# A change to a kernel

A Trainium2 kernel in raw Bass. Each change is traced through the code before it is run; then its result is given, and at the end why.

## The inputs

The reference program's inputs, by name, type and shape:

~~~text
x: float32 [8, 256, 128]
ctx_1024: float32 [8, 64, 128]
L0_attn_W_Q: float32 [16, 64, 128]
L0_attn_W_K: float32 [16, 64, 128]
L0_attn_W_V: float32 [16, 64, 128]
L0_attn_W_O: float32 [16, 128, 64]
L0_xattn_Wq: float32 [128, 128]
L0_xattn_bq: float32 [128]
L0_xattn_Wk: float32 [128, 128]
L0_xattn_bk: float32 [128]
L0_xattn_Wv: float32 [128, 128]
L0_xattn_bv: float32 [128]
L0_xattn_Wo: float32 [128, 128]
L0_xattn_bo: float32 [128]
L0_ffn_router_w: float32 [128, 14]
L0_ffn_rms_w: float32 [14, 128]
L0_ffn_w1: float32 [14, 128, 256]
L0_ffn_w2: float32 [14, 256, 128]
L0_ffn_rms_w_s: float32 [2, 128]
L0_ffn_w1_s: float32 [2, 128, 256]
L0_ffn_w2_s: float32 [2, 256, 128]
L1_attn_W_q: float32 [512, 128]
L1_attn_W_k: float32 [512, 128]
L1_attn_W_v: float32 [128, 128]
L1_attn_W_alpha_w: float32 [512, 128]
L1_attn_W_alpha_b: float32 [512]
L1_attn_W_o: float32 [128, 128]
L1_xattn_Wq: float32 [128, 128]
L1_ffn_router_w: float32 [64, 128]
L1_ffn_e_bias: float32 [64]
L1_ffn_Wg: float32 [64, 128, 64]
L1_ffn_Wu: float32 [64, 128, 64]
L1_ffn_Wd: float32 [64, 64, 128]
L1_ffn_SWg: float32 [128, 128]
L1_ffn_SWu: float32 [128, 128]
L1_ffn_SWd: float32 [128, 128]
~~~

## The kernel

This version passes the check below. Parts that the changes do not touch are left out, as marked.

~~~python
import math
from contextlib import ExitStack
import numpy as np
import concourse.bass as bass
from concourse import mybir
from concourse.alu_op_type import AluOpType as ALU
ACT = mybir.ActivationFunctionType
AX = mybir.AxisListType
F32 = mybir.dt.float32
F32R = mybir.dt.float32r
I32 = mybir.dt.int32
U32 = mybir.dt.uint32
# ... lines 13 to 19 left out
NC_ = N // CH
# ... lines 21 to 25 left out
E1, I1, K1 = 64, 64, 8
# ... lines 27 to 33 left out
def decoder_program(nc, a, out):
# ... lines 35 to 40 left out
    COUNTS_ON = {
# ... lines 42 to 65 left out
        "tok_done": ("halves", 1),
# ... lines 67 to 84 left out
    def sem(name):
        name = COUNTS_ON[name][0] if name in COUNTS_ON else name
        if name not in sems:
            sems[name] = ctx.enter_context(nc.semaphore(name))
        return sems[name]
    def on(name, n):
        return COUNTS_ON[name][1] + n
    def sb(name, shape, dt=F32, scope=ctx):
        return scope.enter_context(nc.sbuf_tensor(name, shape, dt))
    with ctx:
# ... lines 95 to 125 left out
        wql = sb("wql", [128, 128], F32R)
        wrh = sb("wrh", [128, 128], F32R)
        wrl = sb("wrl", [128, 128], F32R)
        wr_in = sb("wr_in", [128, E0R])
        abias = sb("abias", [1, CH])
        abr = sb("abr", [128, CH], F32R)
        onesr = sb("onesr", [128, 128], F32R)
        wo1 = sb("wo1", [128, 128])
        wqe = sb("wqe", [128, 2, 128])
        KK = sb("KK", [128, B * SC])
        vE = sb("vE", [64, B, 128])
        wr1_in = sb("wr1_in", [128, E1])
        wr1h = sb("wr1h", [128, 128], F32R)
        wr1l = sb("wr1l", [128, 128], F32R)
        ebias = sb("ebias", [128, E1])
        wsh = sb("wsh", [128, 384])
# ... lines 142 to 148 stand in the diff
        wd_in = sb("wd_in", [128, 3 * CH + 128], F32, sw)
        wdh = sb("wdh", [128, 3 * CH + 128], F32R, sw)
        wdl = sb("wdl", [128, 3 * CH + 128], F32R, sw)
        pidx = sb("pidx", [128, 2, T], U32, sw)
        gAB = sb("gAB", [128, 2, T], F32, sw)
        keep = sb("keep", [128, 2 * T * 128], F32, sw)
        eqP = keep[:, :].rearrange("p (s t r) -> p s t r", s=2, t=T)
        R = H1 * S
        r0b = [keep[:, n * R:n * R + R] for n in range(2)]
        sa = ExitStack()
        Mh = sb("Mh", [128, H0 * 128], F32R, sa)
        Ml = sb("Ml", [128, H0 * 128], F32R, sa)
        NVh = sb("NVh", [128, H0 * 128], F32R, sa)
        NVl = sb("NVl", [128, H0 * 128], F32R, sa)
        xall = sb("xall", [128, (B + 1) * S], F32, sa)
        xh = [sb(f"xh{k}", [128, S], F32R, sa) for k in range(2)]
# ... lines 165 to 285 left out
        SCo = sb("SCo", [128, T, E1], F32, sf)
        SF = sb("SF", [128, T, E1], F32, sf)
        h1 = sb("h1", [128, T * 8, 4], F32, sf)
        l1 = sb("l1", [128, T * 8, 4], F32, sf)
        h2 = sb("h2", [128, T * 8, 2], F32, sf)
        l2 = sb("l2", [128, T * 8, 2], F32, sf)
        t2 = sb("t2", [128, T * 8, 2], F32, sf)
        h3 = sb("h3", [128, T * 8, 1], F32, sf)
        l3 = sb("l3", [128, T * 8, 1], F32, sf)
        t3 = sb("t3", [128, T * 8, 1], F32, sf)
        GS = sb("GS", [128, T, 12], F32, sf)
        F8 = sb("F8", [128, T, 8], F32, sf)
        FR = sb("FR", [128, T, 8], F32, sf)
        GR = sb("GR", [128, T, 12], F32, sf)
        gm = sb("gm", [128, T, 8], F32, sf)
        FM = sb("FM", [128, T, E1], F32, sf)
        FRP = sb("FRP", [128, T, E1], F32, sf)
        fs = sb("fs", [128, T], F32, sf)
        fi = sb("fi", [128, T], F32, sf)
        GI1 = sb("GI1", [128, T, 128], F32R, sf)
# ... lines 306 to 311 left out
        FU = sb("FU", [128, 2, CH], F32, sf)
        SG16 = sb("SG16", [128, 16, CH], F32, sf)
        U4 = sb("U4", [128, 4, CH], F32, sf)
        FH = sb("FH", [128, 4, CH], F32, sf)
        FHH = sb("FHH", [128, 4, CH], F32R, sf)
        FHL = sb("FHL", [128, 4, CH], F32R, sf)
        OT1 = U4[:, :, :].rearrange("p a c -> p (a c)")
        GW = [GI1[:, :, :].rearrange("p t d -> p (t d)").bitcast(F32), sb("GW", [128, N], F32, sf)]
        sf.close()
        SG = [SG16[:, k, :] for k in range(16)]
        SF2 = SF[:, :, :].rearrange("p t e -> p (t e)")
        UE = ([U4[:, k % 4, :] for k in range(8)] + [GW[1][:, k * CH:k * CH + CH] for k in range(4)]
              + [FU[:, k, :] for k in range(2)] + [SF2[:, k * CH:k * CH + CH] for k in range(2)])
        NEG = -3e38
        SLOT_TOK = bank(7)[:, 256:256 + NT]
        RANK, TOTAL = bank(6)[:, 0:E0R * T], bank(6)[:, 256:256 + E0R * T]
# ... lines 328 to 334 stand in the diff
        xrows = nc.dram_tensor("xrows", (N, 128), F32, kind="Internal").ap()
        yrows = nc.dram_tensor("yrows", (NT * 128, 128), F32, kind="Internal").ap()
        w3s = nc.dram_tensor("w3s", (E1 // 2, 128, 768), F32, kind="Internal").ap()
        block = ctx.enter_context(nc.Block())
        def piece(q):
            r, h = q // 2, q % 2
            return (h * 128, 128) if r == 0 else (256 + h * 256, 256)
        def scores(par, q):
            r, h = q // 2, q % 2
            c = (2 * par + r) * CH + h * (128 if r == 0 else 256)
            return PS[:, c:c + (128 if r == 0 else 256)]
        PTP = bank(4, CH, 2).rearrange("p (a c) -> p a c", a=2)[:, :, 0:384]
        UB, OB = bank(6), bank(7)
        def fold_bank(n):
            return bank(4 + n % 4)
        def bias(n, w):
            return brow[:, n * 128:n * 128 + 128].rearrange("p (o d) -> p o d", o=1).to_broadcast([128, w, 128])
        def cols(start, n):
            return slice(start, start + n) if isinstance(start, int) else ds(start, n)
# ... lines 354 to 362 left out
        def ln_stats(dve, n, c, src=None):
# ... lines 364 to 373 left out
            ln_shift(dve, turn(n, c), slice(4 * c, 4 * c + 4))
# ... lines 375 to 378 left out
        def ln_factors(pool, n, c):
            cc, k = slice(2 * c, 2 * c + 2) if n == 2 else slice(4 * c, 4 * c + 4), turn(n, c)
# ... lines 381 to 396 left out
        def ln_hi(act, n, c):
            act.wait_ge(sem("ln_T"), turn(n, c) + 1)
            act.activation(XTh[:, c * CH:c * CH + CH], ln_bank(n, c), ACT.Copy).then_inc(sem("ln_hi"), 1)
        def ln_lo(dve, n, c):
            dve.wait_ge(sem("ln_hi"), turn(n, c) + 1)
            dve.tensor_tensor(XTl[:, c * CH:c * CH + CH], ln_bank(n, c), XTh[:, c * CH:c * CH + CH].bitcast(F32),
                              ALU.subtract).then_inc(sem("ln_lo"), 1)
# ... lines 404 to 432 left out
        def _(sp):
# ... lines 434 to 444 left out
            for name, dst in (("wd", wd_in), ("abias", abias), ("wo1", wo1), ("wqe", wqe), ("wr1", wr1_in),
                              ("ebias", ebias), ("wsh", wsh)):
                sp.dma_start(dst[tuple([slice(None)] * len(dst.shape))], a[name]).then_inc(sem("l1_in"), 16)
# ... lines 448 to 491 left out
            for g in range(1, B):
# ... lines 493 to 496 left out
                sp.dma_start(Wb[g % 2][:, :].rearrange("p (h t) -> p h t", h=H1),
                             by_batch[g:g + 1, :, :].to_broadcast([128, H1, S])).then_inc(sem(f"decay_in{g % 2}"), 16)
# ... lines 499 to 501 left out
            def gates_in(j, s, half):
                for e in range(2):
                    cc = slice(half * 2 * CH, half * 2 * CH + 2 * CH)
                    sp.dma_start(GW[s][64 * e:64 * e + 64, cc],
                                 coef[cols(j * 2 + e, 1), cc].to_broadcast([64, 2 * CH])).then_inc(sem(f"gates_in{s}{half}"), 16)
# ... lines 507 to 529 left out
            with sp.Fori(2, E1 // 8 - 1) as i:
                for s in range(4):
                    next_gates(i * 4 + s, s, True)
            for s in range(4):
                next_gates(E1 // 2 - 4 + s, s, s < 2)
# ... lines 535 to 537 left out
            for r in range(2):
                sp.wait_ge(sem("last_rows"), on("last_rows", 2 * r + 2))
                tt = slice(T - 4 + 2 * r, T - 2 + 2 * r)
# ... lines 541 to 543 left out
        def _(pool):
# ... lines 545 to 569 left out
            def divide(g, k):
                slot, par = (k - 1) % 4, (k - 1) % 2
                pool.wait_ge(sem("rl_done"), g + 1)
                for r, w in ((0, 128), (1, 256)):
                    v = P[:, slot, 256 * r:256 * r + 2 * w].rearrange("p (h c) -> p h c", h=2)
                    f = rl[:, par, 2 * r:2 * r + 2].rearrange("p (h o) -> p h o", o=1).to_broadcast([128, 2, w])
                    last = pool.tensor_tensor(v, v, f, ALU.mult)
                last.then_inc(sem("norm_done"), 1)
            def split(i, m, raw, w):
                pool.wait_ge(sem(f"split_out{m % 2}"), i * SPLITS // 2 * 16 + m // 2 * 16)
                pool.tensor_tensor(WS[m % 2][:, 0:w], raw, ones[:, 0:1].to_broadcast([128, w]), ALU.mult).then_inc(sem("w_rounded"), 1)
            def split_rest(i, m, raw, w):
                pool.wait_ge(sem("w_rounded"), i * SPLITS + m + 1)
                pool.tensor_tensor(WS[m % 2][:, w:2 * w], raw, WS[m % 2][:, 0:w].bitcast(F32), ALU.subtract).then_inc(sem("split_done"), 1)
            def split_step(i, k):
# ... lines 585 to 592 left out
                elif r == 2:
                    pool.wait_ge(sem(f"split_out{m % 2}"), i * SPLITS // 2 * 16 + m // 2 * 16)
                    pool.tensor_tensor(WS[m % 2][:, 0:HID].bitcast(F32), WR[m % 2][:, 0:HID],
                                       rw[:, cols(i * 4 + q, 1)].to_broadcast([128, HID]), ALU.mult).then_inc(sem("w_rounded"), 1)
# ... lines 597 to 622 left out
            for c in range(NC_):
                cc = slice(c * CH, c * CH + CH)
                pool.wait_ge(sem("q_elu"), 2 * c + 2)
                pool.tensor_tensor(SQ[:, cc], Q[:, cc], Q[:, cc], ALU.mult).then_inc(sem("q_sq"), 1)
            for c in range(NC_):
                cc = slice(4 * c, 4 * c + 4)
# ... lines 629 to 638 left out
            pool.tensor_copy(iotaR[:, :, :], iota128[:, :].rearrange("p (r o) -> p r o", o=1).to_broadcast([128, 128, T])).then_inc(sem("route_consts"), 1)
# ... lines 640 to 647 left out
            def rows_back(b):
                for s, y in enumerate((GA, GB)):
# ... lines 650 to 664 left out
            for b in range(4):
                pool.tensor_copy(dsel[b][:, :, :], sel32[:, 8 * b:8 * b + 8].rearrange("p (h o) -> p h o", o=1)
                                 .to_broadcast([64, H1, 128])).then_inc(sem("dsel_done"), 1)
# ... lines 668 to 672 left out
                    ln_factors(pool, 3, (g - 5) // 2)
                d, f, r0 = dfb[g % 2], gb[g % 2], r0b[g % 2]
                for h in range(2):
                    pool.wait_ge(sem("sgn_done"), 2 * g + h + 1)
                    pool.wait_ge(sem("abs_done"), 2 * g + h + 1)
                    pool.tensor_tensor(later(f, h), later(f, h), later(d, h), ALU.mult).then_inc(sem("signed_done"), 1)
                for h in range(2) if g < B - 1 else (1,):
                    pool.wait_ge(sem("signed_done"), 2 * g + h + 3)
                    pool.tensor_tensor(later(f, h), later(f, h), later(r0, h), ALU.add).then_inc(sem("floor_done"), 1)
            for c in (2, 3):
                ln_factors(pool, 3, c)
            for h in range(2):
                tt = slice(8 * h, 8 * h + 8)
                pool.wait_ge(sem("es_step"), 10 + 2 * h)
                pool.tensor_tensor(SE[:, tt, :], SE[:, tt, :], el[:, tt].rearrange("p (t o) -> p t o", o=1).to_broadcast([128, 8, SC]),
                                   ALU.mult).then_inc(sem("e_prob"), 1)
# ... lines 689 to 695 stand in the diff
            pool.memset(scratch[:, 22:23], 0.0).then_inc(sem("fhh_done"), 1)
            pool.memset(scratch[:, 23:24], 0.0).then_inc(sem("fhl_done"), 2)
# ... lines 698 to 704 stand in the diff
                pool.tensor_tensor(SG[k], SG[k], UE[k], ALU.mult).then_inc(sem("f_early"), 1)
# ... lines 706 to 716 stand in the diff
                    pool.wait_ge(sem("sh_down"), on("sh_down", c - 1))
                pool.tensor_tensor(FHL[:, c % 2, :], FH[:, c % 2, :], FHH[:, c % 2, :].bitcast(F32), ALU.subtract).then_inc(sem("sh_hl"), 1)
            early_product(0)
            early_product(1)
            shared_rest(0)
            early_product(2)
            early_product(3)
# ... lines 724 to 753 stand in the diff
                act.activation(dst, fold_bank(n), ACT.Copy, scale=1.0 if n < 4 else -1.0 / math.sqrt(DH)).then_inc(sem("fold_hi"), 1)
            for n in range(4):
                fold_high(n)
            act.wait_ge(sem("ctx_dve"), CTX_DVE["ck_biased"])
            act.activation(ce[:, :, :], ck[:, :, :], ACT.Exp).then_inc(sem("ctx_act"), 1)
            act.activation(wqh[:, :], wx[:, 3, :], ACT.Copy).then_inc(sem("ctx_act"), 1)
            for n in range(4, 8):
                fold_high(n)
            def split_x(b, slot):
                act.activation(xh[slot][:, :], xall[:, ds(b * S, S)] if not isinstance(b, int) else xall[:, b * S:b * S + S],
                               ACT.Copy).then_inc(sem("xh_done"), 1)
            act.wait_ge(sem("xT_in"), 16)
            act.wait_ge(sem("consts"), 8)
            split_x(0, 0)
            act.wait_ge(sem("ctx_pool"), CTX_POOL["kn_done"])
            act.wait_ge(sem("ctx_pe"), CTX_PE["g2_ready"])
            for b in range(B):
                src = bank(2 + b % 2)[:, b // 2 * 128:b // 2 * 128 + 128]
                act.activation(G2[:, b, :], src, ACT.Copy, scale=kn[:, b:b + 1]).then_inc(sem("ctx_act"), 1)
# ... lines 773 to 780 left out
            with act.Fori(0, B // 2) as i:
                for k in range(STEPS):
                    g = i * STEPS + k
                    act.wait_ge(sem("u_ready"), g + 1)
                    act.activation(Uh[:, :], UB, ACT.Copy).then_inc(sem("u_hi"), 1)
# ... lines 786 to 788 left out
                    act.activation(VO[:, t, 4 * q4:4 * q4 + 4, :], UB, ACT.Copy).then_inc(sem("vo_done"), 1)
# ... lines 790 to 803 left out
            act.activation(kTe[:, :], bank(0), ACT.Copy).then_inc(sem("ctx_act"), 1)
            act.wait_ge(sem("ctx_pe"), CTX_PE["ve_ready"])
            act.activation(vE[:, :, :], bank(1, CH, 2)[0:64, :].rearrange("p (b d) -> p b d", b=B), ACT.Copy).then_inc(sem("ctx_act"), 1)
            act.wait_ge(sem("ctx_pe"), CTX_PE["kk_ready"])
            act.activation(KK[:, :], bank(3), ACT.Copy, scale=1.0 / math.sqrt(D)).then_inc(sem("ctx_act"), 1)
# ... lines 809 to 812 left out
            def scaled_T(c):
                act.wait_ge(sem("ln_T"), NC_ + c + 1)
                act.activation(XTs[:, c * CH:c * CH + CH], bank(c), ACT.Copy).then_inc(sem("ln_hi"), 1)
# ... lines 816 to 824 left out
            def shared_sum(c):
                act.wait_ge(sem("down_done"), 4 * c + 4 if c >= 2 else 8)
                act.activation(OT[:, c * CH:c * CH + CH], bank(c), ACT.Copy).then_inc(sem("sums_out"), 1)
# ... lines 828 to 843 left out
            def slot_out(j):
# ... lines 845 to 847 left out
                act.activation(Y[j % RING][:, :], slot_y, ACT.Copy).then_inc(sem("yt_done"), 1)
# ... lines 849 to 866 left out
            def pair_hi(b):
                act.wait_ge(sem("ln_T"), turn(2, b) + 1)
                act.activation(XTh[:, b * S:b * S + S], XT2, ACT.Copy).then_inc(sem("ln_hi"), 1)
            def query_and_decay(t):
# ... lines 871 to 879 left out
                act.activation(QS[:, p, :], QB, ACT.Copy, scale=1.0 / math.sqrt(64)).then_inc(sem("qs_done"), 1)
# ... lines 881 to 885 left out
            def decay_in(q, src):
                act.wait_ge(sem("ab_T"), q + 1)
                act.activation(AB[:, :, :], src[0:32, :].rearrange("p (n t) -> p n t", n=2), ACT.Copy).then_inc(sem("ab_in"), 1)
# ... lines 889 to 893 left out
            def decay_high(q):
                act.wait_ge(sem("wu_ready"), q + 1)
                act.activation(WUr[q][0:32, :, :], wu[q][:, :, :], ACT.Copy).then_inc(sem("wu_hi"), 1)
            def first_weights(h):
                act.wait_ge(sem("w_bc"), h + 1)
                act.activation(half(Wb[0], h), FW, ACT.Copy).then_inc(sem("w0_out"), 1)
# ... lines 900 to 921 left out
            def state_out(b):
                act.wait_ge(sem("y1_done"), b + 1)
                act.activation(X[:, 2 * b:2 * b + 2, :], y_bank(b).rearrange("p (t d) -> p t d", t=2), ACT.Copy).then_inc(sem("y_out"), 1)
# ... lines 925 to 946 left out
            def rows_T(c):
                act.wait_ge(sem("ln_T"), turn(3, c) + 1)
                act.activation(XTf[:, c * CH:c * CH + CH], ln_bank(3, c), ACT.Copy).then_inc(sem("ln_hi"), 1)
# ... lines 950 to 959 left out
            for c in range(NC_):
                act.wait_ge(sem("e_pe"), c + 1)
                act.activation(PE_T[:, c * CH:c * CH + CH], bank(c)[0:64, :], ACT.Copy).then_inc(sem("e_act"), 1)
            act.preload_act_table(ACT.Sigmoid)
            in_turn(lambda c: ln_norm(act, 4, c), lambda c: ln_hi(act, 4, c), 1)
            for c in range(NC_):
                act.wait_ge(sem("router_T"), c + 1)
                act.activation(FL[:, c * CH:c * CH + CH], bank(4 + c)[0:64, :], ACT.Copy).then_inc(sem("router_out"), 1)
                if c % 2:
                    h = c // 2
                    act.wait_ge(sem("logits_T"), NC_ + h + 1)
                    act.activation(SCo[:, 8 * h:8 * h + 8, :], bank(4 + h).rearrange("p (t e) -> p t e", e=E1),
                                   ACT.Sigmoid).then_inc(sem("f_exp"), 1)
            def early_out(k):
                act.wait_ge(sem("g_ready"), k + 1)
                act.activation(SG[k], bank(4), ACT.Silu).then_inc(sem("fg_done"), 1)
                act.wait_ge(sem("fu_ready"), k + 1)
# ... lines 977 to 983 stand in the diff
                if c >= 2:
                    act.wait_ge(sem("sh_h"), on("sh_h", c - 1))
                act.activation(FG[:, c % 2, :], bank(6), ACT.Silu).then_inc(sem("sh_sg"), 1)
                for k in EARLY[c]:
                    early_out(k)
                act.wait_ge(sem("sh_h"), on("sh_h", c + 1))
                if c >= 2:
                    act.wait_ge(sem("sh_down"), on("sh_down", c - 1))
                act.activation(FHH[:, c % 2, :], FH[:, c % 2, :], ACT.Copy).then_inc(sem("sh_hh"), 1)
            for h in range(2):
                act.wait_ge(sem("f_step"), F_STEPS - 1 + h)
                act.activation(GI1[:, 8 * h:8 * h + 8, 0:64], FM[:, 8 * h:8 * h + 8, :], ACT.Copy).then_inc(sem("f_hi"), 1)
            for c in range(NC_):
                act.wait_ge(sem("gates_T"), c + 1)
                act.activation(SELT1[:, c * CH:c * CH + CH], bank(GATE_BANKS[c]), ACT.Copy).then_inc(sem("gates_out"), 1)
            def coef_out(c):
                act.wait_ge(sem("gates_T"), NC_ + c + 1)
                act.activation(FL[:, c * CH:c * CH + CH], bank(4 + c % 2 * 2)[0:64, :], ACT.Copy).then_inc(sem("coef_T"), 1)
            def round_f(U, k):
                act.wait_ge(sem("fh_done"), U + 1)
                act.activation(FHH[:, (k - 1) % 4, :], FH[:, (k - 1) % 4, :], ACT.Copy).then_inc(sem("fhh_done"), 1)
            act.wait_ge(sem("sh_down"), on("sh_down", NC_))
            for k in range(1, 16):
                if k in (2, 3, 4, 5):
                    coef_out(k - 2)
                round_f(k, k % 8)
                if k in EARLY_LATE:
                    early_out(EARLY_LATE[k])
            with act.Fori(2, E1 // 4) as i:
                for k in range(8):
                    U = i * 8 + k
# ... lines 1015 to 1018 left out
            def final_sum(c):
                act.wait_ge(sem("fdown_done"), E1 * 2 + 7 + c)
                act.activation(OT1[:, c * CH:c * CH + CH], bank(c), ACT.Copy).then_inc(sem("sums_out"), 1)
            final_sum(0)
            final_sum(1)
            round_f(E1 * 2, 0)
# ... lines 1025 to 1029 left out
        def _(dve):
# ... lines 1031 to 1033 left out
            dve.tensor_reduce(halfones[:, :], ident[:, :].rearrange("p (a c) -> p a c", a=2), AX.X, ALU.add).then_inc(sem("halves"), 1)
            by_head = lambda n: bank(n).rearrange("p (a d) -> p a d", a=4)
            def fold_rest(n):
                dve.wait_ge(sem("fold_hi"), n + 1)
                cols = slice(n % 4 * CH, n % 4 * CH + CH)
                hi, lo = (NVh, NVl) if n < 4 else (Mh, Ml)
                dve.scalar_tensor_tensor(lo[:, cols], fold_bank(n), 1.0 if n < 4 else -1.0 / math.sqrt(DH),
                                         hi[:, cols].bitcast(F32), ALU.mult, ALU.subtract).then_inc(sem("fold_lo"), 1)
# ... lines 1042 to 1056 left out
            dve.tensor_tensor(GBT[:, :, :], bank(0, CH, 2).rearrange("p (b d) -> p b d", b=B),
                              blockones[:, :].rearrange("p (o d) -> p o d", o=1).to_broadcast([128, B, 128]),
                              ALU.mult).then_inc(sem("ctx_dve"), 1)
            def split_x(b, slot):
                dve.tensor_tensor(xl[slot][:, :], xall[:, ds(b * S, S)] if not isinstance(b, int) else xall[:, b * S:b * S + S],
                                  xh[slot][:, :].bitcast(F32), ALU.subtract).then_inc(sem("xl_done"), 1)
# ... lines 1063 to 1068 left out
            dve.tensor_tensor(wql[:, :], wx[:, 3, :], wqh[:, :].bitcast(F32), ALU.subtract).then_inc(sem("ctx_dve"), 1)
# ... lines 1070 to 1073 left out
            dve.tensor_tensor(wrl[:, 0:E0R], wr_in[:, :], wrh[:, 0:E0R].bitcast(F32), ALU.subtract).then_inc(sem("ctx_dve"), 1)
# ... lines 1075 to 1097 left out
            with dve.Fori(0, B // 2) as i:
                for k in range(STEPS):
# ... lines 1100 to 1102 left out
                    dve.tensor_tensor(Ul[:, :], UB, Uh[:, :].bitcast(F32), ALU.subtract).then_inc(sem("u_lo"), 1)
# ... lines 1104 to 1123 left out
            for c in range(NC_):
                cc = slice(c * CH, c * CH + CH)
# ... lines 1126 to 1136 left out
            dve.tensor_copy(wr1h[:, 0:E1], wr1_in[:, :]).then_inc(sem("wr1"), 1)
# ... lines 1138 to 1141 left out
            dve.tensor_tensor(abr[32:33, :], abias[:, :], abr[0:1, :].bitcast(F32), ALU.subtract).then_inc(sem("l1_split"), 1)
            dve.tensor_tensor(wr1l[:, 0:E1], wr1_in[:, :], wr1h[:, 0:E1].bitcast(F32), ALU.subtract).then_inc(sem("l1_split"), 1)
            dve.tensor_tensor(wdl[:, :], wd_in[:, :], wdh[:, :].bitcast(F32), ALU.subtract).then_inc(sem("l1_split"), 1)
            dve.tensor_scalar(wo1e[:, :], wo1[:, :], EPS / 2, None, ALU.mult)
            dve.tensor_tensor(wshl[:, :], wsh[:, :], wshh[:, :].bitcast(F32), ALU.subtract).then_inc(sem("l1_split"), 1)
            for c in range(NC_):
                cc = slice(c * CH, c * CH + CH)
# ... lines 1149 to 1175 left out
            by_tile = lambda x: x.rearrange("p e t -> p t e")
            bt = lambda v, w: v.rearrange("p (t o) -> p t o", o=1).to_broadcast([128, T, w])
            be = lambda v: v.rearrange("p (e o) -> p e o", o=1).to_broadcast([128, E0R, T])
            def choose(c):
                cc = slice(4 * c, 4 * c + 4)
# ... lines 1181 to 1193 left out
                dve.tensor_scalar(by_tile(chosen[:, :, cc]), RP[:, cc, 0:E0R], 2.9e38, None, ALU.is_ge).then_inc(sem("chosen_done"), 1)
# ... lines 1195 to 1197 left out
            def gates_step(n):
                if n == 0:
                    done(dve.tensor_tensor(Lg[:, :, :], G20[:, :, 0:E0R], M8[:, :, 0:1].to_broadcast([128, T, E0R]), ALU.subtract))
# ... lines 1201 to 1213 left out
                elif n == 5:
                    after_last()
                    done(dve.tensor_tensor(Lg[:, :, :], Lg[:, :, :], by_tile(chosen[:, :, :]), ALU.mult))
# ... lines 1217 to 1228 left out
                else:
                    s, n = (n - 10) // 3, (n - 10) % 3
                    after_last()
                    if n == 0:
                        done(dve.tensor_tensor(eqE[:, :, :], by_tile((posA, posB)[s][:, :, :]), bt(pext[:, s, :], E0R), ALU.is_equal))
# ... lines 1234 to 1243 left out
            done(dve.tensor_tensor(over[:, :, :], upto[:, :, T - 1:T].to_broadcast([128, E0R, T]),
                                   iotaK[:, :].rearrange("p (o t) -> p o t", o=1).to_broadcast([128, E0R, T]), ALU.is_gt))
# ... lines 1246 to 1251 left out
            done(dve.tensor_tensor(stile[:, :], ctile[:, :], ntile[:, :], ALU.subtract))
# ... lines 1253 to 1258 left out
            done(dve.tensor_reduce(pext[:, 0, :], by_tile(posA[:, :, :]), AX.X, ALU.min))
            done(dve.scalar_tensor_tensor(posB[:, :, :], chosen[:, :, :], FAR, pos[:, :, :], ALU.mult, ALU.add))
            after_last()
            done(dve.tensor_reduce(pext[:, 1, :], by_tile(posB[:, :, :]), AX.X, ALU.max))
# ... lines 1263 to 1273 left out
            across = lambda x, w: x.rearrange("p (o t) -> p o t", o=1).to_broadcast([128, w, x.shape[-1]])
# ... lines 1275 to 1278 left out
            for s in range(2):
# ... lines 1280 to 1284 left out
                for h in range(2):
                    tt = slice(8 * h, 8 * h + 8)
                    dve.tensor_tensor(eqH[:, s, :, tt], iotaR[:, :, tt], across(rslot16[:, s, tt], 128), ALU.is_equal).then_inc(sem("hot_done"), 1)
            done(dve.tensor_tensor(cmpJ[:, :, :], iotaJ[:, :].rearrange("p (j o) -> p j o", o=1).to_broadcast([128, NT, E0R]),
                                   ctile[:, :].rearrange("p (o e) -> p o e", o=1).to_broadcast([128, NT, E0R]), ALU.is_ge))
# ... lines 1290 to 1327 left out
            def pair_stats(b):
                if b:
                    dve.wait_ge(sem("y_sum"), b)
                else:
                    dve.wait_ge(sem("ya_in0"), on("ya_in0", 64))
                    for s, y in enumerate((GA, GB)):
# ... lines 1334 to 1344 left out
                ln_shift(dve, turn(2, b), slice(2 * b, 2 * b + 2))
            def pair_lo(b):
                bb = slice(b * S, b * S + S)
                dve.wait_ge(sem("ln_hi"), turn(2, b) + 1)
                dve.tensor_tensor(XTl[:, bb], XT2, XTh[:, bb].bitcast(F32), ALU.subtract).then_inc(sem("ln_lo"), 1)
            def signed_values(b):
# ... lines 1351 to 1353 left out
                dve.scalar_tensor_tensor(VP[:, b * S:b * S + S], XT2, EPS, VS[:, :], ALU.subtract, ALU.add).then_inc(sem("vp_done"), 1)
# ... lines 1355 to 1364 left out
            def log_decays(q):
# ... lines 1366 to 1371 left out
                dve.tensor_tensor(relu, logs[:, :, 0, :], relu, ALU.subtract).then_inc(sem("log_sum"), 1)
            def decay_levels(q):
# ... lines 1374 to 1380 left out
                dve.tensor_tensor(e[:, 1, :], bv, mb[:, 1:], ALU.subtract)
                dve.wait_ge(sem("r_step"), 5 * q + 2)
                dve.tensor_tensor(e[:, 0, :], e[:, 0, :], mb[:, 1:], ALU.subtract).then_inc(sem("ea_arg"), 1)
            def decay_weights(q):
# ... lines 1385 to 1391 left out
                dve.tensor_tensor(wu[q][:, :, :], e, rd[:, :].rearrange("p (o t) -> p o t", o=1).to_broadcast([32, 2, S]),
                                  ALU.mult).then_inc(sem("wu_ready"), 1)
            def decay_low(q):
                dve.wait_ge(sem("wu_hi"), q + 1)
                dve.tensor_tensor(WUr[q][32:64, :, :], wu[q][:, :, :], WUr[q][0:32, :, :].bitcast(F32), ALU.subtract).then_inc(sem("wu_done"), 1)
# ... lines 1397 to 1424 left out
            def state_scan(g):
                for h in range(2):
                    dve.wait_ge(sem("u_bc"), 2 * g + h + 1)
                    v = VP[:, g * S:g * S + S].rearrange("p (o t) -> p o t", o=1).to_broadcast([128, 4, S])
# ... lines 1429 to 1459 left out
            def state_stats(b):
# ... lines 1461 to 1466 left out
                if b % 2:
                    last.then_inc(sem("ln_ag"), 1)
                    ln_shift(dve, turn(3, b // 2), slice(2 * b - 2, 2 * b + 2))
# ... lines 1470 to 1501 left out
            def masked_scores(h):
# ... lines 1503 to 1505 left out
                dve.tensor_tensor(sev[:, :, 0, :], sc_[:, :, 0, :], cmask[:, 128:192].rearrange("p (o s) -> p o s", o=1)
                                  .to_broadcast([128, B // 2, SC]), ALU.subtract).then_inc(sem("es_step"), 1)
                dve.tensor_copy(sev[:, :, 1, :], sc_[:, :, 1, :]).then_inc(sem("es_step"), 1)
            def row_reduce(h, after, op):
                tt = slice(8 * h, 8 * h + 8)
                dve.wait_ge(sem("es_step"), after)
                dve.tensor_reduce(em[:, tt], SE[:, tt, :], AX.X, op).then_inc(sem("es_step"), 1)
            def less_maximum(h, after):
                tt = slice(8 * h, 8 * h + 8)
                dve.wait_ge(sem("es_step"), after)
                dve.tensor_tensor(SE[:, tt, :], SE[:, tt, :], em[:, tt].rearrange("p (t o) -> p t o", o=1).to_broadcast([128, 8, SC]),
                                  ALU.subtract).then_inc(sem("es_step"), 1)
# ... lines 1518 to 1523 left out
            row_reduce(0, 2, ALU.max)
            last_norm()
            masked_scores(1)
            less_maximum(0, 3)
            row_reduce(1, 5, ALU.max)
            less_maximum(1, 7)
            for h in range(2):
                dve.wait_ge(sem("e_act"), h + 1)
                row_reduce(h, 8 + 2 * h, ALU.add)
                dve.wait_ge(sem("es_step"), 9 + 2 * h)
                dve.reciprocal(el[:, 8 * h:8 * h + 8], em[:, 8 * h:8 * h + 8]).then_inc(sem("es_step"), 1)
            for c in range(NC_):
                dve.wait_ge(sem("e_pe"), NC_ + c + 1)
                add_bank(c, 4 + c)
                dve.wait_ge(sem("x_added"), NC_ + c + 1)
                ln_stats(dve, 4, c)
            for c in range(NC_):
# ... lines 1541 to 1553 stand in the diff
                    count[0] += 1
                    last_step[h] = count[0]
            def by_tile(op):
                return lambda tt: [op(t) for t in range(tt.start, tt.stop)][-1]
            def shared_hidden(c):
                dve.wait_ge(sem("sh_u"), on("sh_u", c + 1))
                dve.wait_ge(sem("sh_sg"), on("sh_sg", c + 1))
                if c >= 2:
                    dve.wait_ge(sem("sh_hl"), on("sh_hl", c - 1))
                    dve.wait_ge(sem("sh_hh"), on("sh_hh", c - 1))
                dve.tensor_tensor(FH[:, c % 2, :], FG[:, c % 2, :], bank(7), ALU.mult).then_inc(sem("sh_h"), 1)
            gr = lambda x, tt: x[:, 8 * tt.start:8 * tt.stop, :]
# ... lines 1566 to 1597 stand in the diff
                                  ALU.subtract).then_inc(sem("fhl_done"), 1)
            dve.wait_ge(sem("sh_hl"), on("sh_hl", NC_))
            dve.wait_ge(sem("sh_hh"), on("sh_hh", NC_))
            dve.wait_ge(sem("sh_down"), on("sh_down", NC_))
            for k in range(16):
                dve.wait_ge(sem("f_early"), k + 1)
                dve.wait_ge(sem("fgb_ready"), k + 1)
                dve.tensor_tensor(FH[:, k % 4, :], SG[k], bank(GATE_BANKS[k % 2]), ALU.mult).then_inc(sem("fh_done"), 1)
                if k:
                    rest_f(k, k)
            with dve.Fori(2, E1 // 4) as i:
                for k in range(8):
                    U = i * 8 + k
                    dve.wait_ge(sem("fg_done"), U + 3)
                    dve.wait_ge(sem("fu_ready"), U + 1)
                    dve.tensor_tensor(FU[:, k % 2, :], FG[:, k % 2, :], bank(6 + k % 2), ALU.mult).then_inc(sem("ft_done"), 1)
                    rest_f(U, k)
# ... lines 1615 to 1618 left out
            rest_f(E1 * 2, 0)
# ... lines 1620 to 1626 left out
        def _(pe):
# ... lines 1628 to 1631 left out
            def fold(n):
# ... lines 1633 to 1636 left out
                for h in range(4):
                    for m in range(2):
                        rows, p = slice(m * 64, m * 64 + 64), n % 4 // 2 * 4 + h
# ... lines 1640 to 1653 left out
            pe.wait_ge(sem("halves"), 1)
# ... lines 1655 to 1660 left out
            for b in range(B):
                r = slice(b % 2 * 64, b % 2 * 64 + 64)
# ... lines 1663 to 1671 left out
            def project_u(g, k):
                b, p = k // PAIRS, k % PAIRS
                for h in range(2):
                    w = slice((2 * p + h) * 128, (2 * p + h) * 128 + 128)
                    last = mm3(UB[:, h * S:h * S + S], (Mh[:, w], Ml[:, w]), (xh[b][:, :], xl[b][:, :]))
                last.then_inc(sem("u_ready"), 1)
            def transposes(g, k):
# ... lines 1679 to 1681 left out
                for h in range(2):
                    for j, c in enumerate((h * 128, 256 + h * 256, 384 + h * 256)):
# ... lines 1684 to 1725 left out
            def project_query(c):
                cc = slice(c * CH, c * CH + CH)
# ... lines 1728 to 1869 left out
            def pair_sum(b):
# ... lines 1871 to 1876 left out
                for t in pair(b):
                    for s, y in enumerate((GA, GB)):
# ... lines 1879 to 1887 left out
            def values(b):
                bb, w = slice(b * S, b * S + S), slice(3 * CH, 3 * CH + 128)
                pe.wait_ge(sem("ln_lo"), NC_ + b + 1)
                mm3(XT2, (wdh[:, w], wdl[:, w]), (XTh[:, bb], XTl[:, bb])).then_inc(sem("dv_ready"), 1)
            def token_products(t):
                p, tok_cols = t % 2, slice(t * 128, t * 128 + 128)
                for n, dst, what, free, lag in ((2, bank(6 + p), "dz_ready", "z_pos", 2), (0, QB, "dq_ready", "qs_done", 1), (1, bank(2 + p), "dk_ready", "pr_done", 2)):
                    if t >= lag:
                        pe.wait_ge(sem(free), t - lag + 1)
                    w = slice(n * CH, n * CH + CH)
# ... lines 1898 to 2070 left out
            def router_logits(c):
                cc = slice(c * CH, c * CH + CH)
                pe.wait_ge(sem("ln_lo"), NC_ + B + c + 1)
                mm3(bank(4 + c), (wr1h[:, :], wr1l[:, :]), (XTh[:, cc], XTl[:, cc])).then_inc(sem("router_T"), 1)
            def logits_by_token(h):
                pe.wait_ge(sem("router_out"), 2 * h + 2)
                for t in range(8 * h, 8 * h + 8):
                    last = pe.transpose(bank(4 + h)[:, t % 8 * E1:t % 8 * E1 + E1], FL[:, t * 128:t * 128 + 128], ident[0:64, 0:64])
# ... lines 2079 to 2086 left out
            def shared_down(c):
                pe.wait_ge(sem("sh_hl"), on("sh_hl", c + 1))
                mm3(bank(c), (wshh[:, 256:384], wshl[:, 256:384]), (FHH[:, c % 2, :], FHL[:, c % 2, :]),
                    start=False, skip=True).then_inc(sem("sh_down"), 1)
# ... lines 2091 to 2096 left out
            def early_unit(k):
                if k % 4 == 0:
                    pe.wait_ge(sem(f"w3_in{k // 4}"), 16)
                pe.wait_ge(sem("f_exp"), 2)
                pe.wait_ge(sem("fg_done"), k + 2)
                mm3(bank(4), *gate_product(k)).then_inc(sem("g_ready"), 1)
                pe.wait_ge(sem("ft_done"), k + 2)
                mm3(bank(5 if k < 14 else 6), *up_product(k)).then_inc(sem("fu_ready"), 1)
            for c in range(NC_):
                cc = slice(c * CH, c * CH + CH)
                if c:
                    pe.wait_ge(sem("sh_sg"), on("sh_sg", c))
                mm3(bank(6), (wshh[:, 0:128], wshl[:, 0:128]), (XTh[:, cc], XTl[:, cc])).then_inc(sem("sh_g"), 1)
                if c:
                    pe.wait_ge(sem("sh_h"), on("sh_h", c))
                mm3(bank(7), (wshh[:, 128:256], wshl[:, 128:256]), (XTh[:, cc], XTl[:, cc])).then_inc(sem("sh_u"), 1)
                for k in EARLY[c]:
                    early_unit(k)
                if c:
                    shared_down(c - 1)
            shared_down(NC_ - 1)
            pe.wait_ge(sem("sh_h"), on("sh_h", NC_))
            pe.wait_ge(sem("ft_done"), 14 + 2)
            for t in range(T):
                pe.wait_ge(sem("gates_split"), 1 + t // 8)
                last = pe.transpose(bank(GATE_BANKS[t // 4])[:, t % 4 * 128:t % 4 * 128 + 128], GI1[:, t, :].bitcast(F32), ident[:, :])
                if t % 4 == 3:
                    last.then_inc(sem("gates_T"), 1)
            def coef_back(c):
                if c >= 2:
                    pe.wait_ge(sem("coef_T"), c - 1)
                for t in tiles(c):
                    last = pe.transpose(bank(4 + c % 2 * 2)[0:64, t % 4 * 128:t % 4 * 128 + 128], FM[:, t, :], ident[:, :])
                last.then_inc(sem("gates_T"), 1)
            def f_down(U, k):
                s, c = (k - 3) // 4 % 4, (k - 3) % 4
                pe.wait_ge(sem("fhl_done"), U)
                mm3(bank(c), (W3h[s][:, 256:384], W3l[s][:, 256:384]), (FHH[:, (k - 3) % 4, :], FHL[:, (k - 3) % 4, :]),
                    start=False, skip=True).then_inc(sem("fdown_done"), 1)
            def gate_weights(k):
                s, c = k // 4, k % 4
                if k < 4:
                    pe.wait_ge(sem("gates_out"), k + 1)
                if k >= 2:
                    pe.wait_ge(sem("fh_done"), k)
                pe.matmul(bank(GATE_BANKS[k % 2]), fsel[s][:, :, :].rearrange("p e i -> p (e i)"), SELT1[:, c * CH:c * CH + CH],
                          start=True, stop=True).then_inc(sem("fgb_ready"), 1)
            pe.wait_ge(sem("f_sel"), 4)
            for k in range(16):
                gate_weights(k)
                if k == 1:
                    pe.wait_ge(sem("gates_out"), NC_)
                    pe.wait_ge(sem("f_step"), F_STEPS)
# ... lines 2150 to 2169 left out
            with pe.Fori(1, E1 // 8) as i:
# ... lines 2171 to 2177 left out
            f_down(E1 * 2, 0)
            f_down(E1 * 2 + 1, 1)
            pe.wait_ge(sem("fg_done"), E1 * 2 + 2)
            pe.wait_ge(sem("ft_done"), E1 * 2 + 2)
            final_T(0)
            final_T(1)
            f_down(E1 * 2 + 2, 2)
            final_T(2)
            final_T(3)
def host_layout(v):
# ... lines 2188 to 2193 left out
    return {k: f(m) for k, m in {
# ... lines 2195 to 2205 left out
        "wr1": v["L1_ffn_router_w"].T, "ebias": np.broadcast_to(v["L1_ffn_e_bias"][None], (128, E1)),
        "wsh": np.concatenate([v["L1_ffn_S" + n] for n in ("Wg", "Wu", "Wd")], axis=1),
        "w3": np.concatenate([v["L1_ffn_" + n].reshape(E1 // 2, 2, D, I1).transpose(0, 2, 1, 3).reshape(E1 // 2, D, 128)
                              for n in ("Wg", "Wu")] + [v["L1_ffn_Wd"].reshape(E1 // 2, 128, D)], axis=2),
# ... lines 2210 to 2221 left out
~~~

## The check

Each version is built for the chip and then run in the instruction-level simulator with its race detector on. The run must end, and the outputs must be finite and agree with the reference within bounds. A version can fail by a data race, a semaphore race, a deadlock, NaN or inf, wrong values, a read of memory that it has not written, or a refusal by the build. The simulator fills memory that was never written with NaN and refuses most reads of bytes that still belong to an earlier tile.

## Change 1, to the kernel above

~~~diff
--- before.py
+++ after.py
@@ -142,7 +142,6 @@
         wshh = sb("wshh", [128, 384], F32R)
         wshl = sb("wshl", [128, 384], F32R)
         tiny = sb("tiny", [128, 1])
-        zero = sb("zero", [128, 1])
         wo1e = sb("wo1e", [128, 128])
         less_half = sb("less_half", [128, 128])
         sw = ExitStack()
@@ -328,7 +327,7 @@
         EARLY = ((0, 1, 2, 3), (4, 5, 6, 7), (8, 9, 10, 11), (12, 13))
         EARLY_LATE = {7: 14, 9: 15}
         GATE_BANKS = (5, 7, 4, 6)
-        F_STEPS, F_GROUPS = 34, 19
+        F_STEPS, F_MASKED = 40, 24
         decay = nc.dram_tensor("decay", (B * H1, S), F32, kind="Internal").ap()
         coef = nc.dram_tensor("coef", (E1, N), F32, kind="Internal").ap()
         w12f = nc.dram_tensor("w12f", (E0, 128, 2 * HID), F32, kind="Internal").ap()
@@ -689,7 +688,6 @@
             for c in range(NC_):
                 ln_factors(pool, 4, c)
             pool.wait_ge(sem("x_added"), NC_ + NC_)
-            pool.memset(zero[:, :], 0.0).then_inc(sem("f_init"), 1)
             pool.memset(GS[:, :, :], NEG).then_inc(sem("f_init"), 1)
             pool.memset(FR[:, :, :], NEG).then_inc(sem("f_init"), 1)
             pool.memset(scratch[:, 21:22], 0.0).then_inc(sem("fh_done"), 1)
@@ -698,7 +696,7 @@
             pool.memset(scratch[:, 1:2], 0.0).then_inc(sem("fg_done"), 2)
             pool.memset(scratch[:, 2:3], 0.0).then_inc(sem("ft_done"), 2)
             pool.memset(scratch[:, 3:4], 0.0).then_inc(sem("fdown_done"), 10)
-            pool.wait_ge(sem("f_init"), 3)
+            pool.wait_ge(sem("f_init"), 2)
             def early_product(k):
                 pool.wait_ge(sem("fg_done"), k + 3)
                 pool.wait_ge(sem("ft_done"), k + 3)
@@ -706,11 +704,6 @@
             for s in range(4):
                 pool.tensor_copy(fsel[s][:, :, :], sel2[:, s * 2:s * 2 + 2].rearrange("p (e o) -> p e o", o=1)
                                  .to_broadcast([128, 2, 64])).then_inc(sem("f_sel"), 1)
-            halves = (slice(0, 8), slice(8, 16))
-            for h, tt in enumerate(halves):
-                pool.wait_ge(sem("f_exp"), h + 1)
-                pool.tensor_tensor(SF[:, tt, :], SCo[:, tt, :], ebias[:, :].rearrange("p (o e) -> p o e", o=1)
-                                   .to_broadcast([128, 8, E1]), ALU.add).then_inc(sem("f_pool"), 1)
             def shared_rest(c):
                 pool.wait_ge(sem("sh_hh"), on("sh_hh", c + 1))
                 if c >= 2:
@@ -724,30 +717,18 @@
             shared_rest(1)
             early_product(4)
             early_product(5)
-            for h, tt in enumerate(halves):
-                pool.wait_ge(sem("f_step"), F_GROUPS + h)
-                g8 = lambda x: x[:, tt, :].rearrange("p t (g e) -> p (t g) e", e=8)
-                pool.tensor_tensor(g8(FM), g8(SF), gm[:, tt, :].rearrange("p t (g o) -> p (t g) o", o=1)
-                                   .to_broadcast([128, 64, 8]), ALU.mult).then_inc(sem("f_mask"), 1)
-                pool.wait_ge(sem("f_mask"), h + 1)
-                pool.tensor_tensor(FM[:, tt, :], FM[:, tt, :], zero[:, 0:1].rearrange("p (t o) -> p t o", o=1)
-                                   .to_broadcast([128, 8, E1]), ALU.add).then_inc(sem("f_pool"), 1)
             for k in range(6, 10):
                 early_product(k)
             shared_rest(2)
             early_product(10)
             shared_rest(3)
             early_product(11)
-            for h, tt in enumerate(halves):
-                pool.wait_ge(sem("f_hi"), h + 1)
-                pool.tensor_tensor(GI1[:, tt, 64:128], FM[:, tt, :], GI1[:, tt, 0:64].bitcast(F32), ALU.subtract).then_inc(sem("gates_split"), 1)
             for k in range(12, 16):
                 early_product(k)
             for c in range(NC_):
                 ln_factors(pool, 5, c)
         @block.scalar
         def _(act):
-            act.preload_act_table_set("natural_log_exp_and_others")
             def fold_high(n):
                 act.wait_ge(sem("fold"), n + 1)
                 dst = (NVh if n < 4 else Mh)[:, n % 4 * CH:n % 4 * CH + CH]
@@ -977,7 +958,7 @@
                 if 4 <= k < 8:
                     act.wait_ge(sem("f_early"), k - 3)
                 if k >= 14:
-                    act.wait_ge(sem("f_pool"), 4)
+                    act.wait_ge(sem("f_step"), F_MASKED)
                 act.activation(UE[k], bank(5 if k < 14 else 6), ACT.Copy).then_inc(sem("ft_done"), 1)
             for c in range(NC_):
                 act.wait_ge(sem("sh_g"), on("sh_g", c + 1))
@@ -1541,13 +1522,13 @@
                 ln_lo(dve, 4, c)
             count = [0]
             last_step = [0, 0]
-            dve.wait_ge(sem("f_init"), 3)
-            def step(ops, pool_steps=0):
-                for h in range(2):
-                    if pool_steps:
-                        dve.wait_ge(sem("f_pool"), pool_steps + h)
+            dve.wait_ge(sem("f_init"), 2)
+            def step(ops, halves=(0, 1)):
+                for h in halves:
+                    if last_step[h]:
+                        dve.wait_ge(sem("f_step"), last_step[h])
                     else:
-                        dve.wait_ge(sem("f_step"), last_step[h])
+                        dve.wait_ge(sem("f_exp"), h + 1)
                     tt = slice(8 * h, 8 * h + 8)
                     last = [op(tt) for op in ops][-1]
                     last.then_inc(sem("f_step"), 1)
@@ -1566,32 +1547,42 @@
             g8 = lambda x, tt: x[:, tt, :].rearrange("p t (g e) -> p (t g) e", e=8)
             tg = lambda x, tt: gr(x, tt).rearrange("p (t g) o -> p t (g o)", g=8)
             b8 = lambda v, w: v.rearrange("p (t o) -> p t o", o=1).to_broadcast([128, 8, w])
+            for h in range(2):
+                step([lambda tt: dve.tensor_tensor(SF[:, tt, :], SCo[:, tt, :], ebias[:, :].rearrange("p (o e) -> p o e", o=1)
+                                                   .to_broadcast([128, 8, E1]), ALU.add)], (h,))
+                step([lambda tt: dve.tensor_tensor(gr(h1, tt), g8(SF, tt)[:, :, 0:4], g8(SF, tt)[:, :, 4:8], ALU.max),
+                      lambda tt: dve.tensor_tensor(gr(l1, tt), g8(SF, tt)[:, :, 0:4], g8(SF, tt)[:, :, 4:8], ALU.min)], (h,))
+                step([lambda tt: dve.tensor_tensor(gr(h2, tt), gr(h1, tt)[:, :, 0:2], gr(h1, tt)[:, :, 2:4], ALU.max),
+                      lambda tt: dve.tensor_tensor(gr(t2, tt), gr(h1, tt)[:, :, 0:2], gr(h1, tt)[:, :, 2:4], ALU.min),
+                      lambda tt: dve.tensor_tensor(gr(l2, tt), gr(l1, tt)[:, :, 0:2], gr(l1, tt)[:, :, 2:4], ALU.max)], (h,))
+                step([lambda tt: dve.tensor_tensor(gr(l2, tt), gr(l2, tt), gr(t2, tt), ALU.max)], (h,))
+                step([lambda tt: dve.tensor_tensor(gr(h3, tt), gr(h2, tt)[:, :, 0:1], gr(h2, tt)[:, :, 1:2], ALU.max),
+                      lambda tt: dve.tensor_tensor(gr(t3, tt), gr(h2, tt)[:, :, 0:1], gr(h2, tt)[:, :, 1:2], ALU.min),
+                      lambda tt: dve.tensor_tensor(gr(l3, tt), gr(l2, tt)[:, :, 0:1], gr(l2, tt)[:, :, 1:2], ALU.max)], (h,))
+                step([lambda tt: dve.tensor_tensor(gr(l3, tt), gr(l3, tt), gr(t3, tt), ALU.max)], (h,))
+                step([lambda tt: dve.tensor_tensor(GS[:, tt, 0:8], tg(h3, tt), tg(l3, tt), ALU.add)], (h,))
             shared_hidden(0)
-            step([lambda tt: dve.tensor_tensor(gr(h1, tt), g8(SF, tt)[:, :, 0:4], g8(SF, tt)[:, :, 4:8], ALU.max),
-                  lambda tt: dve.tensor_tensor(gr(l1, tt), g8(SF, tt)[:, :, 0:4], g8(SF, tt)[:, :, 4:8], ALU.min)], pool_steps=1)
-            step([lambda tt: dve.tensor_tensor(gr(h2, tt), gr(h1, tt)[:, :, 0:2], gr(h1, tt)[:, :, 2:4], ALU.max),
-                  lambda tt: dve.tensor_tensor(gr(t2, tt), gr(h1, tt)[:, :, 0:2], gr(h1, tt)[:, :, 2:4], ALU.min),
-                  lambda tt: dve.tensor_tensor(gr(l2, tt), gr(l1, tt)[:, :, 0:2], gr(l1, tt)[:, :, 2:4], ALU.max)])
-            step([lambda tt: dve.tensor_tensor(gr(l2, tt), gr(l2, tt), gr(t2, tt), ALU.max)])
-            step([lambda tt: dve.tensor_tensor(gr(h3, tt), gr(h2, tt)[:, :, 0:1], gr(h2, tt)[:, :, 1:2], ALU.max),
-                  lambda tt: dve.tensor_tensor(gr(t3, tt), gr(h2, tt)[:, :, 0:1], gr(h2, tt)[:, :, 1:2], ALU.min),
-                  lambda tt: dve.tensor_tensor(gr(l3, tt), gr(l2, tt)[:, :, 0:1], gr(l2, tt)[:, :, 1:2], ALU.max)])
-            step([lambda tt: dve.tensor_tensor(gr(l3, tt), gr(l3, tt), gr(t3, tt), ALU.max)])
-            step([lambda tt: dve.tensor_tensor(GS[:, tt, 0:8], tg(h3, tt), tg(l3, tt), ALU.add)])
             step([by_tile(lambda t: dve.max(F8[:, t, :], GS[:, t, 0:8]))])
-            shared_hidden(1)
             step([lambda tt: dve.tensor_copy(FR[:, tt, 0:4], F8[:, tt, 0:4])])
             step([by_tile(lambda t: dve.match_replace(GR[:, t, :], FR[:, t, :], GS[:, t, :], -NEG))])
             step([lambda tt: dve.tensor_scalar(gm[:, tt, :], GR[:, tt, 0:8], 2.9e38, None, ALU.is_ge)])
-            shared_hidden(2)
-            step([by_tile(lambda t: dve.max(F8[:, t, :], FM[:, t, :]))], pool_steps=3)
+            step([lambda tt: dve.tensor_tensor(g8(FM, tt), g8(SF, tt), gm[:, tt, :].rearrange("p t (g o) -> p (t g) o", o=1)
+                                               .to_broadcast([128, 64, 8]), ALU.mult)])
+            step([lambda tt: dve.tensor_scalar(FM[:, tt, :], FM[:, tt, :], 0.0, None, ALU.add)])
+            step([by_tile(lambda t: dve.max(F8[:, t, :], FM[:, t, :]))])
             step([by_tile(lambda t: dve.match_replace(FRP[:, t, :], F8[:, t, :], FM[:, t, :], NEG))])
-            shared_hidden(3)
+            shared_hidden(1)
             step([lambda tt: dve.scalar_tensor_tensor(FM[:, tt, :], FRP[:, tt, :], -2.9e38, SCo[:, tt, :], ALU.is_le, ALU.mult)])
             step([lambda tt: dve.tensor_reduce(fs[:, tt], FM[:, tt, :], AX.X, ALU.add)])
             step([lambda tt: dve.tensor_scalar(fs[:, tt], fs[:, tt], 0.4, 0.4e-20, ALU.mult, ALU.add)])
             step([lambda tt: dve.reciprocal(fi[:, tt], fs[:, tt])])
             step([lambda tt: dve.tensor_tensor(FM[:, tt, :], FM[:, tt, :], b8(fi[:, tt], E1), ALU.mult)])
+            shared_hidden(2)
+            for h in range(2):
+                tt = slice(8 * h, 8 * h + 8)
+                dve.wait_ge(sem("f_hi"), h + 1)
+                dve.tensor_tensor(GI1[:, tt, 64:128], FM[:, tt, :], GI1[:, tt, 0:64].bitcast(F32), ALU.subtract).then_inc(sem("gates_split"), 1)
+            shared_hidden(3)
             def rest_f(U, k):
                 dve.wait_ge(sem("fhh_done"), U + 1)
                 dve.tensor_tensor(FHL[:, (k - 1) % 4, :], FH[:, (k - 1) % 4, :], FHH[:, (k - 1) % 4, :].bitcast(F32),
~~~

### Trace

1. The hunks in order.
 - `zero` [128,1] is dropped from SBUF.
 - `F_STEPS` goes from 34 to 40, and `F_MASKED = 24` replaces `F_GROUPS`.
 - Pool loses the `zero` memset; its `f_init` wait goes from 3 to 2.
 - Pool loses the bias add (`SCo`, `ebias` to `SF`, `f_pool`).
 - Pool loses the group mask and zero add (`FM`, `f_mask`, `f_pool`).
 - Pool loses the low split of `GI1` (`f_hi` wait, `gates_split`).
 - Scalar loses `preload_act_table_set`.
 - Scalar's `early_out` for k>=14 waits on `f_step` 24 instead of `f_pool` 4.
 - Vector: `f_init` wait goes to 2, and `step` takes `halves` and waits on `f_exp` for its first use.
 - Vector: the bias add and six tree steps run per half. The mask, zero add and `GI1` split move here, and `shared_hidden(0..3)` move.

2. `zero` and `f_init`. Does any reader of `zero` stay? Its only printed uses were the memset and Pool's add, and both are gone. The new add uses the immediate 0.0. `f_init` now gets two increments, from the `GS` and `FR` memsets, and both waits ask for 2. This closes.

3. Step counts. Each half runs bias, h1/l1, h2/t2/l2, l2, h3/t3/l3, l3, GS: 7 steps. Half 0 ends at 7, half 1 at 14. Then two per step: max 16, copy 18, match_replace 20, gm 22, mask multiply 24, zero add 26, max 28, FRP 30, FM select 32, reduce 34, scale 36, reciprocal 38, last multiply 40. This equals `F_STEPS = 40`, and `F_MASKED = 24` is the mask multiply.

4. Does `last_step[h]` order the same-engine chains? The first trip of half 0 has `last_step[0] == 0`, so it waits `f_exp` 1; half 1 waits `f_exp` 2. Scalar increments `f_exp` once after each half of `SCo`. Next, half 0 waits `f_step` 1, and so on; half 1's second step waits 8. After that, max for half 0 waits 7 and gives 15; max for half 1 waits 14 and gives 16. The copy for half 0 waits 15. Every dependent pair has a completion wait, which matters because the Trainium skill's VectorE page says that the DRAIN does not make a same-engine read-after-write safe. Ops inside one step do not read each other: `h2`, `t2`, `l2` come from `h1`, `l1`, and the combination is a separate step.

5. `SF` overwritten by `UE[14]` and `UE[15]`. Scalar writes these through `SF2` after `act.wait_ge(sem("f_step"), F_MASKED)`. The last read of `SF` is the mask multiply, steps 23 and 24. Later steps read `FM`, `FRP` and `SCo`. The mask multiply increments on completion, so count 24 covers both halves. No overwrite race arises. The wait comes in `early_out(14)`, after Scalar's shared-expert loop.

6. `ebias` is now read by Vector. It is DMAed by the sync engine with `l1_in`, together with `wsh`, which Vector also reads in `wshl`. The Vector wait on `l1_in` lies in left-out lines, so this cannot be closed from the print and carries no weight.

7. Operand legality. `tensor_scalar` with add and the broadcast `tensor_tensor` calls work on SBUF fp32 operands. The `GI1` split writes an F32R tile from Vector, as `XTl` and `wdl` do. No PSUM operand is added. The removed preload concerns a hint, and the removed buffer only shrinks the space.

8. Now the moved `shared_hidden` calls, with waits. `EARLY` has four entries and Vector calls c = 0..3, so `NC_` is 4. Vector order is now: 14 half steps, shared_hidden(0), steps 15 to 30, shared_hidden(1), steps 31 to 40, shared_hidden(2), then
 `dve.wait_ge(sem("f_hi"), h + 1)` with the split, for h = 0, 1, and only then shared_hidden(3).

9. Does c = 0 pass? shared_hidden(0) needs `sh_u` 1 and `sh_sg` 1. TensorE writes banks 6 and 7 for c = 0 with no shared wait, and Scalar runs Silu after `sh_g` 1. Both arrive. Scalar runs `early_out` 0..3, then waits `sh_h` 1, gets it, and writes `FHH` for `sh_hh` 1. TensorE for c = 1 needs `sh_sg` 1 and `sh_h` 1.

10. c = 1: `early_out(4..7)` waits `f_early` 1..4. Pool has early_product 0 to 3 before shared_rest(1), with shared_rest(0) in between needing `sh_hh` 1. All arrive. shared_hidden(1) gives `sh_h` 2, and Scalar gives `sh_hh` 2.

11. c = 2: Vector additionally waits `sh_hl` 1 and `sh_hh` 1, given above. `sh_sg` 3 needs Scalar's Silu for c = 2, which waits `sh_h` 1. shared_hidden(2) gives `sh_h` 3, and Scalar can finish c = 2. So Vector reaches the new `f_hi` wait with `f_step` at 40 and `sh_h` at base + 3.

12. Who increments `f_hi`? The printed producer is Scalar:
 `act.wait_ge(sem("f_step"), F_STEPS - 1 + h)` then `act.activation(GI1[:, 8 * h:8 * h + 8, 0:64], ...).then_inc(sem("f_hi"), 1)`.
 The values 39 and 40 are reached. But this stands after the whole `for c in range(NC_)` loop. In that loop's last trip, c = 3, stands
 `act.wait_ge(sem("sh_h"), on("sh_h", c + 1))`, which is `on("sh_h", 4)`.

13. Can the fourth `sh_h` come? `sh_h` is incremented only by `shared_hidden`, once per call. Three calls precede the `f_hi` wait, and the fourth follows it on the same Vector stream. A sequencer handles its waits in stream order, so shared_hidden(3) cannot go ahead of a wait in front of it. Scalar likewise cannot reach the `f_hi` activations before its `sh_h` wait.
 - Vector waits for `f_hi` 1, which Scalar issues after `sh_h` 4.
 - Scalar waits for `sh_h` 4, which Vector issues after `f_hi` 1.

14. Can another increment break the circle? `sh_h` may share a semaphore with an earlier name, since `on` adds a base, but the base stands for increments already spent and the wait needs four beyond it. In the version before, the `f_hi` wait was on Pool, after shared_rest(3), while Vector went straight through shared_hidden(3). That circle did not exist there. The move of the split onto Vector ahead of shared_hidden(3) created it.

15. The other engines. TensorE for c = 3 needs `sh_sg` 3 and `sh_h` 3, so it issues `sh_u` 4 and goes on to `shared_down(2)`. At `shared_down(3)` it waits for `sh_hl` 4, which Pool gives only after `sh_hh` 4 from Scalar. Pool stalls in shared_rest(3) on the same count. All four compute engines end up waiting, on any timing.

16. Weighing. The step counts, `F_MASKED`, `f_init` and the reuse of `SF` close. The `ebias` load wait is unseen. The circle between `f_hi` and `sh_h` is certain on every schedule and needs no data condition. No race or unwritten read was found in the lines before it. The forecast is a deadlock between Vector and Scalar at the `GI1` low split.

Verdict before the run: it deadlocks (chance of passing: 2 in 100).

### Result

The version deadlocked.

~~~text
DeadlockException: Deadlock detected!
simulate(): machine quiescent with 13 timeline(s) still parked — deadlock:
  Core 0: ACT waits for DVE, DVE waits for ACT.
  The program has branches, so an instruction said to be still to come may never run.
  Core 0: ACT is stuck at I-2799 (EventSemaphore, just before kernel.py:973): u_lo (Sem222) is 67 and must be >= 68. DVE I-4785 (TensorTensor, kernel.py:1545) would add 1, but comes 4 instructions after I-4778, where DVE is stuck.
  Core 0: DVE is stuck at I-4778 (TensorTensor, kernel.py:1584): f_hi (Sem224) is 0 and must be >= 1. ACT I-2802 (Activation, kernel.py:976) would add 1, but comes 2 instructions after I-2799, where ACT is stuck; 1 more instruction would add to it.
  Core 0: SP is stuck at I-390 (DMACopy, kernel.py:510): coef_T (Sem127) is 0 and must be >= 1. ACT I-2817 (Activation, kernel.py:982) would add 1, but comes 10 instructions after I-2799, where ACT is stuck; 3 more instructions would add to it.
  Core 0: PE is stuck at I-8849 (Matmult, kernel.py:1620): rl_done (Sem145) is 68 and must be >= 6
~~~

## Trying a fix

Step 13 found the circle: ACT is parked with u_lo, the carrier of sh_h, at 67 of 68, and DVE with f_hi at 0 of 1. A repair must issue the fourth sh_h before the first f_hi wait; moving shared_hidden(3) up keeps the split on Vector.

~~~diff
--- before.py
+++ after.py
@@ -1579,9 +1579,9 @@
             step([lambda tt: dve.tensor_tensor(FM[:, tt, :], FM[:, tt, :], b8(fi[:, tt], E1), ALU.mult)])
             shared_hidden(2)
+            shared_hidden(3)
             for h in range(2):
                 tt = slice(8 * h, 8 * h + 8)
                 dve.wait_ge(sem("f_hi"), h + 1)
                 dve.tensor_tensor(GI1[:, tt, 64:128], FM[:, tt, :], GI1[:, tt, 0:64].bitcast(F32), ALU.subtract).then_inc(sem("gates_split"), 1)
-            shared_hidden(3)
             def rest_f(U, k):
                 dve.wait_ge(sem("fhh_done"), U + 1)
~~~

shared_hidden(3) needs sh_u 4, sh_sg 4, sh_hl 2 and sh_hh 2, and none of these rests on f_hi. Scalar then passes its last sh_h wait and issues f_hi at f_step 39 and 40. No count or buffer changes. A second fault behind the deadlock, around GI1, SF or a shared semaphore in left-out lines, is the remaining risk; it weighs little. Chance of passing: 91 in 100.

The patched version passed the check.

The pass confirms that the moved call clears the circle and that no second fault shows in the simulator; the patched version was not run on a chip. The patch cures the fault and keeps the split on Vector, which now starts behind `shared_hidden(3)`. "A repair must issue the fourth sh_h before the first f_hi wait" is too strong: Scalar's `f_hi` activations could instead go before its last `sh_h` wait.

## Why change 1 failed

The deciding rule comes from the code: each stream meets its waits in order, so an increment that stands behind a wait cannot help to satisfy that wait. Before the change the wait for `f_hi` was on Pool, after `shared_rest(3)`, and Vector reached `shared_hidden(3)` without it. A chip would hang too (not run); the Trainium skill's page on debugging hangs lists an unsatisfiable set of semaphore waits as a cause.

The trace in hindsight. Steps 12 and 13 decided it, and both hold. The recount agrees with step 3: 14 half steps plus 13 two-half steps give 40, with the mask multiply at 24. Step 14 took the base of the shared semaphore from left-out lines, and the message's numbers fit a base of 64. Step 6 left the `ebias` load open; the patched version keeps that Vector read, so the simulator run closes it there. Step 7 called the removed table preload a hint without support; the patched version lacks the preload too and passes.

To carry over. When work is moved to another engine's stream, list each wait it brings and check that its producer does not stand, directly or through other engines, behind a wait for something the receiving engine issues only later.
